# A change to a kernel

A Trainium2 kernel in raw Bass. Each change is traced through the code before it is run; then its result is given, and at the end why.

## The inputs

From the reference program:

~~~python
kernel_name = 'mk_seq_postln_d1_jaxref_r8_8416f4'
_drawn_inputs = setup_inputs
def setup_inputs(seed: int=0):
    np.random.seed(seed)
    _w = jnp.asarray
    def _L0_attn_setup():
        import jax, jax.numpy as jnp
        import numpy as np
        INFTY_APPROX = 1e+30
        ROTARY_BASE = 10000.0
        D_HEAD = 128
        def rope(x, base=ROTARY_BASE):
            *_, length, width = x.shape
            half = width // 2
            positions = jnp.arange(length)[:, None].astype(jnp.float32)
            ang_freqs = jnp.power(base, -jnp.arange(half) / half)[None, :]
            radians = positions * ang_freqs
            cos = jnp.cos(radians).astype(x.dtype)[None, None]
            sin = jnp.sin(radians).astype(x.dtype)[None, None]
            even, odd = jnp.split(x, 2, axis=-1)
            return jnp.concatenate([even * cos - odd * sin, even * sin + odd * cos], axis=-1)
        key = jax.random.key(seed)
        ks = jax.random.split(key, 5)
        B, T, M, H, D = (2, 256, 128, 8, D_HEAD)
        x = jax.random.normal(ks[0], (B, T, M), dtype=jnp.float32)
        scale = M ** (-0.5)
        wq = jax.random.normal(ks[1], (M, H, D), dtype=jnp.float32) * scale
        wk = jax.random.normal(ks[2], (M, H, D), dtype=jnp.float32) * scale
        wv = jax.random.normal(ks[3], (M, H, D), dtype=jnp.float32) * scale
        wo = jax.random.normal(ks[4], (H, D, M), dtype=jnp.float32) * scale
        return {'x': x, 'wq': wq, 'wk': wk, 'wv': wv, 'wo': wo}
    _L0_attn_in = _L0_attn_setup()
    def _L0_ffn_setup():
        import jax, jax.numpy as jnp
        import numpy as np
        EPS = 1e-12
        def rms_norm(t, gamma):
            n = jnp.maximum(jnp.linalg.norm(t, axis=-1, keepdims=True), EPS)
            scale = jnp.sqrt(jnp.asarray(t.shape[-1], t.dtype))
            return t / n * scale * gamma
        key = jax.random.key(seed)
        ks = jax.random.split(key, 4)
        b, s, d = (4, 512, 128)
        e, t = (8, 64)
        hidden = 4 * d
        return {'x': jax.random.normal(ks[0], (b, s, d), dtype=jnp.float32), 'gamma_x': jnp.ones((d,), dtype=jnp.float32), 'gamma_slot': jnp.ones((d,), dtype=jnp.float32), 'slot_embeds': jax.random.normal(ks[1], (e, t, d), dtype=jnp.float32), 'w1': jax.random.normal(ks[2], (d, hidden), dtype=jnp.float32) * (1.0 / np.sqrt(d)), 'w2': jax.random.normal(ks[3], (hidden, d), dtype=jnp.float32) * (1.0 / np.sqrt(hidden))}
    _L0_ffn_in = _L0_ffn_setup()
    _d = {'L0_attn_x': _L0_attn_in['x'], 'L0_attn_wq': _L0_attn_in['wq'], 'L0_attn_wk': _L0_attn_in['wk'], 'L0_attn_wv': _L0_attn_in['wv'], 'L0_attn_wo': _L0_attn_in['wo'], 'L0_ffn_gamma_x': _L0_ffn_in['gamma_x'], 'L0_ffn_gamma_slot': _L0_ffn_in['gamma_slot'], 'L0_ffn_slot_embeds': _L0_ffn_in['slot_embeds'], 'L0_ffn_w1': _L0_ffn_in['w1'], 'L0_ffn_w2': _L0_ffn_in['w2']}
    _x0 = _d['L0_attn_x']
    _d['L0_attn_x'] = jax.random.normal(jax.random.fold_in(jax.random.key(seed), 1), (8, 1024, 128), dtype=_x0.dtype)
    del _x0
    return _d
def setup_inputs(seed=0):
    import zlib
    import numpy as np
    out = dict(_drawn_inputs(seed))
    spreads = {'L0_ffn_gamma_x': (1.0, 0.2), 'L0_ffn_gamma_slot': (1.0, 0.2)}
    factors = {}
    for name, (base, spread) in spreads.items():
        noise = np.random.default_rng([zlib.crc32(name.encode()), seed]).standard_normal(out[name].shape)
        drawn = base * np.exp(spread * noise) if base else spread * noise
        out[name] = jnp.asarray(drawn.astype(out[name].dtype))
    for name, factor in factors.items():
        out[name] = (out[name] * factor).astype(out[name].dtype)
    return out
~~~

## The kernel

This version passes the check below. Parts that the changes do not touch are left out, as marked.

~~~python
from contextlib import ExitStack
import numpy as np
import concourse.bass as bass
from concourse import mybir
P = 128
BANK = 512
ALU = mybir.AluOpType
ACT = mybir.ActivationFunctionType
AX = mybir.AxisListType
F32 = mybir.dt.float32
F32R = mybir.dt.float32r
BF16 = mybir.dt.bfloat16
# ... lines 13 to 19 stand in the diff
    def sb(self, name, shape, dt):
        return self.ctx.enter_context(self.nc.sbuf_tensor(name, shape, dt))
    def ps(self, name, shape):
        return self.ctx.enter_context(self.nc.psum_tensor(name, shape, F32))
    def sem(self, name):
        return self.ctx.enter_context(self.nc.semaphore(name))
def matmul_split(pe, out, stat_hi, stat_lo, mov_hi, mov_lo, start, stop):
    pe.matmul(out, stat_hi, mov_hi, start=start, stop=False, skip_group_check=True)
    pe.matmul(out, stat_hi, mov_lo, start=False, stop=False, skip_group_check=True)
    return pe.matmul(out, stat_lo, mov_hi, start=False, stop=stop, skip_group_check=True)
def wait_apart(eng, sem, value, ticks):
    eng.wait_ge(sem, value)
    eng.sem_inc(ticks, 1)
def f32(ap):
    return ap.bitcast(F32)
def prepare_block(nc, x, wq, wk, wv, wo, w_split, x_split):
    B, T, M = x.shape
    H = wq.shape[1]
    NT = T // P
    with ExitStack() as ctx:
# ... lines 40 to 48 stand in the diff
        ident_made = s.sem("ident_made0")
# ... lines 50 to 58 stand in the diff
        @block.sync
        def _(sp):
            for i, w in enumerate((wq, wk, wv)):
                sp.dma_start(w_raw[:, i, :], w.rearrange("m h d -> m (h d)")).then_inc(w_landed, 16)
# ... lines 63 to 71 stand in the diff
            pool.wait_ge(ident_made, 1)
            pool.affine_select(out=ident[:, :], in_=ident[:, :], compare_op=ALU.not_equal, fill=1.0,
                               base=0, pattern=[[-1, P]], channel_multiplier=1).then_inc(ident_made, 1)
        @block.scalar
        def _(act):
            def load(b):
                act.dma_start(x_row[:, b % 2, :, :],
                              x[b, :, :].rearrange("(t p) m -> p t m", p=P)).then_inc(x_landed[b % 2], 16)
            load(0)
            load(1)
            act.wait_ge(wv_turned, 1)
            act.activation(wv_t[:, :, :], ps_w[:, 0, :].rearrange("p (h m) -> p h m", h=H),
                           ACT.Copy).then_inc(wv_copied, 1)
            for b in range(B):
                act.wait_ge(x_turned, b + 1)
# ... lines 87 to 100 stand in the diff
            for i, (hi, lo, scale) in enumerate(((WQ_HI, WQ_LO, 1.0 / P), (WK_HI, WK_LO, 1.0))):
                raw = w_raw[:, i, :].rearrange("p (h d) -> p h d", h=H)
                dve.tensor_scalar(w_out[:, :, hi, :], raw, scale, None, ALU.mult).then_inc(qk_split, 1)
                dve.wait_ge(qk_split, 2 * i + 1)
# ... lines 105 to 115 stand in the diff
                                  ALU.subtract).then_inc(x_lo, 1)
        @block.tensor
        def _(pe):
            pe.wait_ge(ident_made, 2)
            pe.wait_ge(w_landed, 64)
            for h in range(H):
                last = pe.transpose(ps_w[:, 0, h * P:(h + 1) * P], w_raw[:, 2, h * P:(h + 1) * P], ident[:, :])
            last.then_inc(wv_turned, 1)
            pe.wait_ge(wv_copied, 1)
            for h in range(H):
                last = pe.matmul(ps_w[:, 1, h * P:(h + 1) * P], wv_t[:, h, :],
                                 w_raw[:, 3, h * P:(h + 1) * P], start=True, stop=True)
            last.then_inc(wvo_made, 1)
            for b in range(B):
# ... lines 130 to 135 stand in the diff
def rope_tables(T, D):
    half = D // 2
    freq = np.power(np.float32(ROTARY_BASE), -np.arange(half, dtype=np.float32) / np.float32(half))
    ang = (np.arange(T, dtype=np.float32)[:, None] * freq.astype(np.float32)[None, :]).T
    cos, sin = np.cos(ang).astype(np.float32), np.sin(ang).astype(np.float32)
    return np.concatenate([cos, cos]), np.concatenate([-sin, sin])
SLOT_TILES = ((7,), (6,), (5,), (4,), (3, 2), (1, 0))
TILES = (7, 6, 5, 4, 3, 2, 1, 0)
TURN_BANKS = tuple(
    [(s, [(t, 0, 4)]) if half == 0 else (s, [(t, 4, t + 1)])
# ... lines 146 to 153 stand in the diff
    assert NT == 8 and H % 2 == 0
    width = {t: P * (t + 1) for t in TILES}
    p_at, at = {}, 0
    for t in TILES:
        p_at[t] = at
        at += width[t]
    stat_col = {t: i for i, t in enumerate(TILES)}
# ... lines 161 to 174 stand in the diff
        inv = s.sb("inv", [P, 2, NT], F32)
        ident = s.sb("ident1", [P, P], F32)
        ident_b = s.sb("ident_b", [P, P], BF16)
        mask_b = s.sb("mask_b", [P, P], BF16)
        zeros_b = s.sb("zeros_b", [P, BANK], BF16)
        ps_slot = s.ps("ps_slot", [P, 2, T])
        ps_turn = s.ps("ps_turn", [P, 2, BANK])
# ... lines 182 to 245 stand in the diff
            pool.memset(ident_b[:, :], 0.0).then_inc(consts, 1)
            pool.memset(mask_b[:, :], 0.0).then_inc(consts, 1)
            pool.memset(zeros_b[:, :], 0.0).then_inc(consts, 1)
            pool.memset(y_out[:, :], 0.0).then_inc(y_free, 1)
            pool.wait_ge(consts, 4)
            for m in (ident, ident_b):
                pool.affine_select(out=m[:, :], in_=m[:, :], compare_op=ALU.not_equal, fill=1.0,
# ... lines 253 to 255 left out
            def rotate(which, count):
                pool.wait_ge(rot_mul, count * 2)
                pool.tensor_tensor(unrot[which][:, :], unrot[which][:, :], swapped[which][:, :],
                                   ALU.add).then_inc(rot_sum, 1)
            def norm(head_no, par, slot_no):
                wait_apart(pool, inverted, head_no * 6 + slot_no + 1, ticks)
# ... lines 262 to 267 left out
            def head(head_no, par):
                norm(head_no, par, 0)
                norm(head_no, par, 1)
                norm(head_no, par, 2)
                norm(head_no, par, 3)
                rotate(0, head_no * 2 + 3)
                norm(head_no, par, 4)
                norm(head_no, par, 5)
                rotate(1, head_no * 2 + 4)
            with pool.Fori(0, B) as b:
                with pool.Fori(0, H // 2) as pair:
                    for par in range(2):
                        head(b * H + pair * 2 + par, par)
# ... lines 281 to 339 stand in the diff
                    for par in range(2):
                        head(b * H + pair * 2 + par, par)
                act.wait_ge(pv_done, b * H + H)
# ... lines 343 to 354 stand in the diff
                    dve.tensor_reduce(neg_max[:, par, c:c + 1], slot(fill, par)[:, i * BANK:i * BANK + width[t]],
                                      AX.X, ALU.max, negate=True).then_inc(maxed, 1)
            def invert(head_no, par, slot_no):
                dve.wait_ge(exped, head_no * 6 + slot_no + 1)
# ... lines 359 to 391 stand in the diff
                nxt = 1 - par
                rowmax(head_no, par, 0)
# ... lines 394 to 453 stand in the diff
                        out = slot(fill, par)[:, i * BANK + c0:i * BANK + c0 + n]
                        pe.matmul(out, q[:, 0, rows], k[:, 0, c0:c0 + n], start=True, stop=False,
                                  skip_group_check=True)
                        if c0 + n == width[t]:
                            pe.matmul(out[:, n - P:n], ident_b[:, :], mask_b[:, :], start=False, stop=False,
                                      skip_group_check=True)
                        pe.matmul(out, q[:, 0, rows], k[:, 1, c0:c0 + n], start=False, stop=False,
                                  skip_group_check=True)
                        last = pe.matmul(out, q[:, 1, rows], k[:, 0, c0:c0 + n], start=False, stop=True,
                                         skip_group_check=True)
                last.then_inc(filled, 1)
            def turn(head_no, par, slot_no):
                c = max(stat_col[t] for t in SLOT_TILES[slot_no])
                pe.wait_ge(normed, head_no * NT + c + 1)
# ... lines 468 to 474 stand in the diff
                            last = pe.transpose(ps_turn[:, bank, at:at + P],
# ... lines 476 to 527 stand in the diff
                    loads = b * (H // 2) + pair
                    head(heads, 0, loads * 32 + 32)
                    head(heads + 1, 1, loads * 32 + 64)
                pe.wait_ge(y_copied, b + 1)
                zero_y()
def ffn_block(nc, x, y_t, gamma_x, gamma_slot, slots, w1, w2, out):
    B, T, D = x.shape
    N = slots.shape[0] * slots.shape[1]
    F = w1.shape[1]
    NT, NC, FC = T // P, N // P, F // P
    assert D == P and N == BANK and F == BANK and NT == 8 and B % 2 == 0
    with ExitStack() as ctx:
# ... lines 540 to 567 left out
        inv = s.sb("inv1", [P, 4 + NT], F32)
# ... lines 569 to 582 left out
        w_landed, in_landed = s.sem("w_landed1"), s.sem("in_landed_f")
        consts, setup, se_norm = s.sem("consts1"), s.sem("setup"), s.sem("se_norm")
        ticks, dve_ticks = s.sem("ticks1"), s.sem("dve_ticks")
        filled, turned = s.sem("filled1"), s.sem("turned1")
# ... lines 587 to 590 left out
        turn_lo, zt_lo, z_lo = s.sem("turn_lo1"), s.sem("zt_lo"), s.sem("z_lo")
        slot_in_hi, slot_in_lo = s.sem("slot_in_hi"), s.sem("slot_in_lo")
        hid_lo, proc_lo = s.sem("hid_lo"), s.sem("proc_lo")
        exped, turn_hi = s.sem("exped1"), s.sem("turn_hi1")
# ... lines 595 to 600 left out
        FILLS = 14
        F_ROWS = (3, 4, 5, 6, 7, 8, 9, 10)
        F_H01, F_H23, F_A1, F_OUT, F_BACK, F_A2 = range(11, 17)
        def slot(fill):
            return ps_slot[:, (fill - 1) % 2, :]
# ... lines 606 to 609 left out
        def turn_view(bank_no, part):
            src = ps_turn[:, bank_no % 2, :].rearrange("p (j c) -> p j c", c=P)
# ... lines 612 to 618 left out
        def _(sp):
            def load(b):
                sp.dma_start(y_in[:, :], y_t[b, :, :]).then_inc(in_landed, 16)
                sp.dma_start(x_row[:, :, :], x[b, :, :].rearrange("(t p) m -> p t m", p=P)).then_inc(in_landed, 16)
            sp.dma_start(gammas[:, 0:1], gamma_x.rearrange("(p a) -> p a", a=1)).then_inc(w_landed, 16)
            sp.dma_start(gammas[:, 1:2], gamma_slot.rearrange("(p a) -> p a", a=1)).then_inc(w_landed, 16)
            sp.dma_start(se_raw[:, :, :], slots.rearrange("e t d -> (e t) d").rearrange("(c p) d -> p c d", p=P))\
              .then_inc(w_landed, 16)
            load(0)
            sp.dma_start(w1_raw[:, :], w1).then_inc(w_landed, 16)
            sp.dma_start(w2_raw[:, :, :], w2.rearrange("(c p) d -> p c d", p=P)).then_inc(w_landed, 16)
            def batch(b, ahead):
                if ahead:
                    sp.wait_ge(added, b * 2 + 1)
                    load(b + 1)
                sp.wait_ge(out_made, b * NT + NT)
# ... lines 635 to 639 left out
            sp.wait_ge(out_free, 16 * B + 1)
        @block.gpsimd
        def _(pool):
# ... lines 643 to 648 left out
            class Steps:
                at = 0
            def step(ins, base):
                Steps.at += 1
                ins.then_inc(ln_step, 1)
                wait_apart(pool, ln_step, base + Steps.at, ticks)
# ... lines 655 to 672 left out
            def norm_rows(b, i):
                wait_apart(pool, inverted, b * 12 + i + 1, ticks)
                _, row = row_tile(i, 1)
                pool.tensor_scalar(row, row, inv[:, i:i + 1], 1.0, ALU.mult, ALU.mult).then_inc(normed, 1)
# ... lines 677 to 687 left out
            def batch(b, par, ahead):
# ... lines 689 to 706 left out
        def _(act):
            def exp(b, k):
                for i in ROW_SLOTS[k]:
                    act.wait_ge(maxed, b * 12 + i + 1)
                    src, row = row_tile(i, F_ROWS[k])
                    last = act.activation(row, src, ACT.Exp, bias=neg_max[:, i:i + 1], accum_out=sums[:, i:i + 1])
                last.then_inc(exped, 1)
            def split_turn(b, bank_no):
                act.wait_ge(turned, b * 16 + bank_no + 2)
                dst, src = turn_view(bank_no, 0)
# ... lines 717 to 725 left out
            def batch(b, ahead):
# ... lines 727 to 748 left out
                for c in range(FC):
                    fill = (F_H01, F_H23)[c // 2]
# ... lines 751 to 770 left out
        def _(dve):
# ... lines 772 to 807 left out
            def rowmax(b, k):
                dve.wait_ge(filled, b * FILLS + F_ROWS[k])
                for i in ROW_SLOTS[k]:
                    src, _ = row_tile(i, F_ROWS[k])
                    dve.tensor_reduce(neg_max[:, i:i + 1], src, AX.X, ALU.max, negate=True).then_inc(maxed, 1)
            def invert(b, k):
                dve.wait_ge(exped, b * 8 + k + 1)
                for i in ROW_SLOTS[k]:
                    dve.reciprocal(inv[:, i:i + 1], sums[:, i:i + 1]).then_inc(inverted, 1)
            def split_turn(b, bank_no):
                dve.wait_ge(turn_hi, b * 16 + bank_no + 1)
                dst, src = turn_view(bank_no, 1)
                dve.tensor_tensor(dst, src, f32(turn_view(bank_no, 0)[0]), ALU.subtract).then_inc(turn_lo, 1)
            dve.wait_ge(in_landed, 32)
# ... lines 822 to 824 left out
            def batch(b, par, ahead):
# ... lines 826 to 829 left out
                for k in range(2, 8):
# ... lines 831 to 834 left out
                    if k == 6:
# ... lines 836 to 839 left out
                        dve.scalar_tensor_tensor(slot_in[:, 1, :], ps_acc[:, 0, :], gammas[:, 0:1],
                                                 f32(slot_in[:, 0, :]), ALU.mult, ALU.subtract).then_inc(slot_in_lo, 1)
                split_turn(b, 12)
                split_turn(b, 13)
                for c in range(FC):
                    dve.wait_ge(hid_hi, b * FC + c + 1)
                    dve.tensor_tensor(hid_s[:, 1, c, :], hid[:, c, :], f32(hid_s[:, 0, c, :]),
                                      ALU.subtract).then_inc(hid_lo, 1)
                split_turn(b, 14)
                split_turn(b, 15)
                if ahead:
                    dve.wait_ge(in_landed, b * 32 + 64)
                    add_stats(b * FILLS + F_A1, F_A1, x_row, res, 0, b * 2 + 2, stats_b)
                dve.wait_ge(proc_hi, b + 1)
                dve.tensor_tensor(proc[:, 1, :], ps_acc[:, 1, :], f32(proc[:, 0, :]), ALU.subtract).then_inc(proc_lo, 1)
# ... lines 855 to 865 left out
        def _(pe):
            pe.wait_ge(consts, 3)
            def transposes(src, fill):
                for t in range(NT):
                    last = pe.transpose(slot(fill)[:, t * P:(t + 1) * P], src(t), ident[:, :])
                last.then_inc(filled, 1)
            def rows(k):
                for i in ROW_SLOTS[k]:
                    dst, _ = row_tile(i, F_ROWS[k])
                    if i < 4:
                        own = slice(i * P, (i + 1) * P)
                        for c in range(2):
                            cols = slice(c * BANK, (c + 1) * BANK)
# ... lines 879 to 884 left out
                last.then_inc(filled, 1)
            def turn(b, k):
                for n, i in enumerate(ROW_SLOTS[k]):
                    pe.wait_ge(normed, b * 12 + i + 1)
                    _, row = row_tile(i, 1)
                    for half in range(len(ROW_SLOTS[k]) % 2 + 1):
                        bank_no = 2 * k + n + half
                        pe.wait_ge(turn_lo, b * 16 + bank_no + 1)
# ... lines 893 to 896 left out
            pe.wait_ge(in_landed, 32)
# ... lines 898 to 904 left out
            def batch(b, ahead):
# ... lines 906 to 910 left out
                for k in range(2, 6):
                    pe.wait_ge(exped, b * 8 + k - 1)
                    rows(k)
                    turn(b, k - 1)
                pe.wait_ge(turn_lo, b * 16 + 8 + 2)
# ... lines 916 to 920 left out
                for k in range(6, 8):
                    pe.wait_ge(exped, b * 8 + k - 1)
                    rows(k)
                    turn(b, k - 1)
                for c in range(FC):
                    fill = (F_H01, F_H23)[c // 2]
                    if c % 2 == 0:
                        pe.wait_ge(exped, b * 8 + 7 + c // 2)
# ... lines 929 to 934 left out
                    if c % 2 == 1:
                        last.then_inc(filled, 1)
                turn(b, 7)
                if ahead:
                    pe.wait_ge(in_landed, b * 32 + 64)
# ... lines 940 to 949 left out
                pe.wait_ge(turn_lo, b * 16 + 16 + 2)
                pe.wait_ge(gelued, b * FC + FC)
                for h in range(2):
                    cols = slice(h * BANK, (h + 1) * BANK)
# ... lines 954 to 957 left out
                last.then_inc(filled, 1)
# ... lines 959 to 965 left out
            with pe.Fori(0, B - 1) as b:
                batch(b, True)
            batch(B - 1, False)
# ... lines 969 to 976 stand in the diff
    ffn_block(nc, x, y_t, gamma_x, gamma_slot, slots, w1, w2, out)
_INS = ["L0_attn_x", "L0_attn_wq", "L0_attn_wk", "L0_attn_wv", "L0_attn_wo", "L0_ffn_gamma_x",
        "L0_ffn_gamma_slot", "L0_ffn_slot_embeds", "L0_ffn_w1", "L0_ffn_w2"]
def kernel(**inputs):
# ... lines 981 to 983 left out
    arrays = {f"in_{name}": np.ascontiguousarray(inputs[name]) for name in _INS}
# ... lines 985 to 992 left out
~~~

## The check

Each version is built for the chip and then run in the instruction-level simulator with its race detector on. The run must end, and the outputs must be finite and agree with the reference within bounds. A version can fail by a data race, a semaphore race, a deadlock, NaN or inf, wrong values, a read of memory that it has not written, or a refusal by the build. The simulator fills memory that was never written with NaN and refuses most reads of bytes that still belong to an earlier tile.

## Change 1, to the kernel above

~~~diff
--- before.py
+++ after.py
@@ -13,7 +13,10 @@
 ROTARY_BASE = 10000.0
 MASKED = -1e30
 LN_EPS = 1e-5
-WQ_HI, WQ_LO, WK_HI, WK_LO, WVO_HI, WVO_LO = range(6)
+WQ_HI, WQ_LO, WK_HI, WK_LO, WVO = range(5)
+NW = 5
+X_HI, X_LO, X_WHOLE = range(3)
+NX = 3
 class Scope:
     def __init__(self, nc, ctx):
         self.nc, self.ctx = nc, ctx
@@ -40,9 +43,11 @@
         s = Scope(nc, ctx)
         w_raw = s.sb("w_raw", [P, 4, H * P], F32)
         wv_t = s.sb("wv_t", [P, H, P], F32)
-        w_out = s.sb("w_out", [P, H, 6, P], F32R)
+        w_out = s.sb("w_out", [P, H, 4, P], F32R)
+        wvo = s.sb("wvo", [P, H, P], F32)
         x_row = s.sb("x_row", [P, 2, NT, M], F32)
         x_out = s.sb("x_out", [P, 2, 2, T], F32R)
+        x_whole = s.sb("x_whole", [P, 2, T], F32)
         ident = s.sb("ident0", [P, P], F32)
         ps_w = s.ps("ps_w", [P, 2, H * P])
         ps_x = s.ps("ps_x", [P, 2, T])
@@ -50,9 +55,9 @@
         w_landed = s.sem("w_landed")
         qk_split = s.sem("qk_split")
         wv_turned, wv_copied = s.sem("wv_turned"), s.sem("wv_copied")
-        wvo_made, wvo_copied, wvo_split = s.sem("wvo_made"), s.sem("wvo_copied"), s.sem("wvo_split")
+        wvo_made, wvo_copied = s.sem("wvo_made"), s.sem("wvo_copied")
         x_landed = [s.sem(f"x_landed{i}") for i in range(2)]
-        x_turned, x_hi, x_lo = s.sem("x_turned"), s.sem("x_hi"), s.sem("x_lo")
+        x_turned, x_hi, x_lo, x_copied = s.sem("x_turned"), s.sem("x_hi"), s.sem("x_lo"), s.sem("x_copied")
         x_stored = [s.sem(f"x_stored{i}") for i in range(2)]
         w_stored = s.sem("w_stored")
         block = ctx.enter_context(nc.Block())
@@ -63,9 +68,11 @@
             sp.dma_start(w_raw[:, 3, :].rearrange("p (h m) -> p h m", h=H),
                          wo.rearrange("h d m -> d h m")).then_inc(w_landed, 16)
             sp.wait_ge(qk_split, 4)
-            sp.wait_ge(wvo_split, 1)
-            sp.dma_start(w_split.rearrange("h m s d -> m h s d"), f32(w_out[:, :, :, :])).then_inc(w_stored, 16)
-            sp.wait_ge(w_stored, 16)
+            out = w_split.rearrange("h m s d -> m h s d")
+            sp.dma_start(out[:, :, 0:WVO, :], f32(w_out[:, :, :, :])).then_inc(w_stored, 16)
+            sp.wait_ge(wvo_copied, 1)
+            sp.dma_start(out[:, :, WVO, :], wvo[:, :, :]).then_inc(w_stored, 16)
+            sp.wait_ge(w_stored, 32)
         @block.gpsimd
         def _(pool):
             pool.memset(ident[:, :], 0.0).then_inc(ident_made, 1)
@@ -87,14 +94,16 @@
                 if b + 2 < B:
                     load(b + 2)
                 if b >= 2:
-                    act.wait_ge(x_stored[b % 2], 16 * (b // 2))
+                    act.wait_ge(x_stored[b % 2], 32 * (b // 2))
                 act.activation(x_out[:, b % 2, 0, :], ps_x[:, b % 2, :], ACT.Copy).then_inc(x_hi, 1)
+                act.activation(x_whole[:, b % 2, :], ps_x[:, b % 2, :], ACT.Copy).then_inc(x_copied, 1)
                 act.wait_ge(x_lo, b + 1)
-                act.dma_start(x_split[b, :, :, :], f32(x_out[:, b % 2, :, :])).then_inc(x_stored[b % 2], 16)
-                if b == B - 1:
-                    act.dma_start(x_split[B, :, :, :], f32(x_out[:, b % 2, :, :])).then_inc(x_stored[b % 2], 16)
-            act.wait_ge(x_stored[0], 16 * (B // 2))
-            act.wait_ge(x_stored[1], 16 * (B // 2 + 1))
+                act.wait_ge(x_copied, b + 1)
+                for at in (b, B) if b == B - 1 else (b,):
+                    act.dma_start(x_split[at, :, 0:X_WHOLE, :], f32(x_out[:, b % 2, :, :])).then_inc(x_stored[b % 2], 16)
+                    act.dma_start(x_split[at, :, X_WHOLE, :], x_whole[:, b % 2, :]).then_inc(x_stored[b % 2], 16)
+            act.wait_ge(x_stored[0], 32 * (B // 2))
+            act.wait_ge(x_stored[1], 32 * (B // 2 + 1))
         @block.vector
         def _(dve):
             dve.wait_ge(w_landed, 64)
@@ -105,11 +114,7 @@
                 dve.scalar_tensor_tensor(w_out[:, :, lo, :], raw, scale, f32(w_out[:, :, hi, :]),
                                          ALU.mult, ALU.subtract).then_inc(qk_split, 1)
             dve.wait_ge(wvo_made, 1)
-            made = ps_w[:, 1, :].rearrange("p (h m) -> p h m", h=H)
-            dve.tensor_copy(w_out[:, :, WVO_HI, :], made).then_inc(wvo_copied, 1)
-            dve.wait_ge(wvo_copied, 1)
-            dve.tensor_tensor(w_out[:, :, WVO_LO, :], made, f32(w_out[:, :, WVO_HI, :]),
-                              ALU.subtract).then_inc(wvo_split, 1)
+            dve.tensor_copy(wvo[:, :, :], ps_w[:, 1, :].rearrange("p (h m) -> p h m", h=H)).then_inc(wvo_copied, 1)
             for b in range(B):
                 dve.wait_ge(x_hi, b + 1)
                 dve.tensor_tensor(x_out[:, b % 2, 1, :], ps_x[:, b % 2, :], f32(x_out[:, b % 2, 0, :]),
@@ -130,6 +135,7 @@
                 pe.wait_ge(x_landed[b % 2], 16 * (b // 2 + 1))
                 if b >= 2:
                     pe.wait_ge(x_lo, b - 1)
+                    pe.wait_ge(x_copied, b - 1)
                 for t in range(NT):
                     last = pe.transpose(ps_x[:, b % 2, t * P:(t + 1) * P], x_row[:, b % 2, t, :], ident[:, :])
                 last.then_inc(x_turned, 1)
@@ -146,8 +152,11 @@
      for s, t in enumerate((7, 6, 5, 4)) for half in range(2)]
     + [(4, [(3, 0, 4)]), (4, [(2, 0, 3)]), (5, [(1, 0, 2), (0, 0, 1)])])
 NB_TURN = len(TURN_BANKS)
-BANKS_G1 = 8
+BANKS_HIGH = 8
 FILLS = 9
+F_V0 = 3
+F_S7, F_S6, F_Q, F_S5, F_K, F_S4, F_S32, F_V, F_S10, F_S7_NEXT, F_S6_NEXT = range(4, 15)
+SCORE_FILLS = (F_S7, F_S6, F_S5, F_S4, F_S32, F_S10)
 def attention_block(nc, w_split, x_split, rope_c, rope_s, y_t, B, H, T):
     NT = T // P
     D = P
@@ -161,14 +170,16 @@
     with ExitStack() as ctx:
         s = Scope(nc, ctx)
         rope = s.sb("rope", [P, 2, T], F32)
-        w_in = [s.sb(f"w_in{i}", [P, 6, D], F32R) for i in range(2)]
+        w_in = [s.sb(f"w_in{i}", [P, 4, D], F32R) for i in range(2)]
+        wvo_in = [s.sb(f"wvo_in{i}", [P, D], F32) for i in range(2)]
         x_in = [s.sb(f"x_in{i}", [P, 2, T], F32R) for i in range(2)]
+        xw_in = [s.sb(f"xw_in{i}", [P, T], F32) for i in range(2)]
         qk = [[s.sb(f"{n}{i}", [P, 2, T], F32R) for n in "qk"] for i in range(2)]
-        v_in = [s.sb(f"v{i}", [P, 2, T], F32R) for i in range(2)]
+        v_in = [s.sb(f"v{i}", [P, T], F32) for i in range(2)]
         unrot = [s.sb(f"unrot_{n}", [P, T], F32) for n in "qk"]
         swapped = [s.sb(f"swapped_{n}", [P, T], F32) for n in "qk"]
         probs = s.sb("probs", [P, at], F32)
-        pt = [s.sb("pt_low", [P, 2, 4, BANK], F32R), s.sb("pt_high", [P, 2, 8, BANK], F32R)]
+        pt = [s.sb("pt_low", [P, 4, BANK], F32), s.sb("pt_high", [P, 8, BANK], F32)]
         y_out = s.sb("y_out", [P, T], F32)
         neg_max = s.sb("neg_max", [P, 2, NT], F32)
         sums = s.sb("sums", [P, 2, NT], F32)
@@ -182,64 +193,73 @@
         ps_y = s.ps("ps_y", [P, 2, BANK])
         consts, ticks = s.sem("consts"), s.sem("ticks")
         rope_landed = s.sem("rope_landed")
-        in_landed = [s.sem(f"in_landed{i}") for i in range(2)]
+        w_landed = [s.sem(f"w_landed{i}") for i in range(2)]
+        x_landed = [s.sem(f"x_landed_a{i}") for i in range(2)]
         filled = s.sem("filled")
         turned = s.sem("turned")
-        y_zeroed = s.sem("y_zeroed")
         pv_done = s.sem("pv_done")
         maxed = s.sem("maxed")
         inverted = s.sem("inverted")
-        v_lo, rot_mul, qk_lo, turn_lo = s.sem("v_lo"), s.sem("rot_mul"), s.sem("qk_lo"), s.sem("turn_lo")
+        v_copied, rot_mul, qk_lo = s.sem("v_copied"), s.sem("rot_mul"), s.sem("qk_lo")
         exped = s.sem("exped")
-        v_hi, qk_raw, qk_hi, turn_hi = s.sem("v_hi"), s.sem("qk_raw"), s.sem("qk_hi"), s.sem("turn_hi")
+        qk_raw, qk_hi, turn_copied = s.sem("qk_raw"), s.sem("qk_hi"), s.sem("turn_copied")
         y_copied, y_free = s.sem("y_copied"), s.sem("y_free")
         normed = s.sem("normed")
         rot_sum = s.sem("rot_sum")
         swap_landed = [s.sem(f"swap_landed_{n}") for n in "qk"]
-        F_S7, F_S6, F_V, F_S5, F_Q, F_S4, F_K, F_S32, F_S10 = range(3, 12)
         def slot(fill, par):
             return ps_slot[:, (fill + par * FILLS - 1) % 2, :]
-        def turn_views(bank_no, par, part):
+        def turn_views(bank_no, par):
             at = 0
             bank = (bank_no + par * NB_TURN) % 2
             for t, j0, j1 in TURN_BANKS[bank_no][1]:
                 c = (t % 4) * P
                 src = ps_turn[:, bank, at:at + (j1 - j0) * P].rearrange("p (j c) -> p j c", c=P)
-                yield pt[t // 4][:, part, j0:j1, c:c + P], src
+                yield pt[t // 4][:, j0:j1, c:c + P], src
                 at += (j1 - j0) * P
         block = ctx.enter_context(nc.Block())
         @block.sync
         def _(sp):
-            sp.dma_start(rope[:, 0, :], rope_c).then_inc(rope_landed, 16)
-            sp.dma_start(rope[:, 1, :], rope_s).then_inc(rope_landed, 16)
-            def load(w_head, x_batch, par):
-                sp.dma_start(f32(w_in[par][:, :, :]), w_split[w_head, :, :, :]).then_inc(in_landed[par], 16)
-                sp.dma_start(f32(x_in[par][:, :, :]), x_split[x_batch, :, :, :]).then_inc(in_landed[par], 16)
+            def load_w(head, par):
+                sp.dma_start(f32(w_in[par][:, :, :]), w_split[head, :, 0:WVO, :]).then_inc(w_landed[par], 16)
+                sp.dma_start(wvo_in[par][:, :], w_split[head, :, WVO, :]).then_inc(w_landed[par], 16)
+            def load_x(batch, par):
+                sp.dma_start(f32(x_in[par][:, :, :]), x_split[batch, :, 0:X_WHOLE, :]).then_inc(x_landed[par], 16)
+                sp.dma_start(xw_in[par][:, :], x_split[batch, :, X_WHOLE, :]).then_inc(x_landed[par], 16)
             def swap(which, raw_count):
                 sp.wait_ge(qk_raw, raw_count)
                 for half in range(2):
                     sp.dma_start(swapped[which][64 * half:64 * half + 64, :],
                                  unrot[which][64 - 64 * half:128 - 64 * half, :]).then_inc(swap_landed[which], 16)
-            load(0, 0, 0)
-            load(1, 0, 1)
+            load_w(0, 0)
+            load_x(0, 0)
+            sp.dma_start(rope[:, 0, :], rope_c).then_inc(rope_landed, 16)
+            sp.dma_start(rope[:, 1, :], rope_s).then_inc(rope_landed, 16)
+            load_w(1, 1)
+            load_x(0, 1)
             swap(0, 1)
             swap(1, 2)
             def head(head_no, par, next_w, next_x):
-                sp.wait_ge(filled, head_no * FILLS + F_V)
-                load(next_w, next_x, par)
+                sp.wait_ge(filled, head_no * FILLS + F_S6)
+                load_w(next_w, par)
+                if next_x is None:
+                    sp.sem_inc(x_landed[par], 32)
+                else:
+                    load_x(next_x, par)
                 swap(0, head_no * 2 + 3)
                 swap(1, head_no * 2 + 4)
             with sp.Fori(0, B) as b:
                 with sp.Fori(0, H // 2 - 1) as pair:
                     for par in range(2):
-                        head(b * H + pair * 2 + par, par, pair * 2 + 2 + par, b)
+                        head(b * H + pair * 2 + par, par, pair * 2 + 2 + par, None)
                 for par in range(2):
                     head(b * H + (H - 2 + par), par, par, b + 1)
                 sp.wait_ge(y_copied, b + 1)
                 sp.dma_start(y_t[b, :, :], y_out[:, :]).then_inc(y_free, 16)
             sp.wait_ge(y_free, 16 * B + 1)
             for par in range(2):
-                sp.wait_ge(in_landed[par], 32 * (B * H // 2 + 1))
+                sp.wait_ge(w_landed[par], 32 * (B * H // 2 + 1))
+                sp.wait_ge(x_landed[par], 32 * (B * H // 2 + 1))
         @block.gpsimd
         def _(pool):
             pool.memset(ident[:, :], 0.0).then_inc(consts, 1)
@@ -281,59 +301,53 @@
         @block.scalar
         def _(act):
             def exp(head_no, par, slot_no):
-                fill = (F_S7, F_S6, F_S5, F_S4, F_S32, F_S10)[slot_no]
                 for i, t in enumerate(SLOT_TILES[slot_no]):
                     c = stat_col[t]
                     act.wait_ge(maxed, head_no * NT + c + 1)
-                    src = slot(fill, par)[:, i * BANK:i * BANK + width[t]]
+                    src = slot(SCORE_FILLS[slot_no], par)[:, i * BANK:i * BANK + width[t]]
                     last = act.activation(probs[:, p_at[t]:p_at[t] + width[t]], src, ACT.Exp,
                                           bias=neg_max[:, par, c:c + 1], accum_out=sums[:, par, c:c + 1])
                 last.then_inc(exped, 1)
-            def raw(which, fill_no, par, fill, count):
+            def raw(which, fill_no, fill, par):
                 act.wait_ge(filled, fill_no)
-                if count is not None:
-                    act.wait_ge(qk_lo, count)
                 act.activation(unrot[which][:, :], slot(fill, par), ACT.Copy).then_inc(qk_raw, 1)
             def split_hi(which, par, count):
                 act.wait_ge(rot_sum, count)
                 act.activation(qk[par][which][:, 0, :], unrot[which][:, :], ACT.Copy).then_inc(qk_hi, 1)
-            def v_split_hi(head_no, par):
-                act.wait_ge(filled, head_no * FILLS + F_V)
-                for h in range(2):
-                    cols = slice(h * BANK, (h + 1) * BANK)
-                    act.activation(v_in[par][:, 0, cols], slot(F_V, par)[:, cols], ACT.Copy).then_inc(v_hi, 1)
-            def turn_split_hi(head_no, par, bank_no):
+            def copy_turn(head_no, par, bank_no):
                 act.wait_ge(turned, head_no * NB_TURN + bank_no + 1)
-                for dst, src in turn_views(bank_no, par, 0):
+                for dst, src in turn_views(bank_no, par):
                     last = act.activation(dst, src, ACT.Copy)
-                last.then_inc(turn_hi, 1)
-            raw(0, 1, 0, 1, None)
-            raw(1, 2, 0, 2, None)
+                last.then_inc(turn_copied, 1)
+            act.sem_inc(turn_copied, 2)
+            raw(0, 1, 1, 0)
+            raw(1, 2, 2, 0)
             split_hi(0, 0, 1)
             split_hi(1, 0, 2)
             def head(head_no, par):
                 nxt = 1 - par
                 exp(head_no, par, 0)
                 exp(head_no, par, 1)
-                v_split_hi(head_no, par)
-                turn_split_hi(head_no, par, 0)
-                turn_split_hi(head_no, par, 1)
+                act.wait_ge(qk_lo, head_no * 2 + 1)
+                raw(0, head_no * FILLS + F_Q, F_Q, par)
+                copy_turn(head_no, par, 0)
+                copy_turn(head_no, par, 1)
                 exp(head_no, par, 2)
-                turn_split_hi(head_no, par, 2)
-                turn_split_hi(head_no, par, 3)
-                raw(0, head_no * FILLS + F_Q, par, F_Q, head_no * 2 + 1)
-                turn_split_hi(head_no, par, 4)
-                turn_split_hi(head_no, par, 5)
+                copy_turn(head_no, par, 2)
+                copy_turn(head_no, par, 3)
+                act.wait_ge(qk_lo, head_no * 2 + 2)
+                raw(1, head_no * FILLS + F_K, F_K, par)
                 exp(head_no, par, 3)
-                raw(1, head_no * FILLS + F_K, par, F_K, head_no * 2 + 2)
-                turn_split_hi(head_no, par, 6)
-                turn_split_hi(head_no, par, 7)
+                copy_turn(head_no, par, 4)
+                copy_turn(head_no, par, 5)
                 exp(head_no, par, 4)
+                copy_turn(head_no, par, 6)
+                copy_turn(head_no, par, 7)
                 exp(head_no, par, 5)
                 split_hi(0, nxt, head_no * 2 + 3)
-                turn_split_hi(head_no, par, 8)
-                turn_split_hi(head_no, par, 9)
-                turn_split_hi(head_no, par, 10)
+                copy_turn(head_no, par, 8)
+                copy_turn(head_no, par, 9)
+                copy_turn(head_no, par, 10)
                 split_hi(1, nxt, head_no * 2 + 4)
             with act.Fori(0, B) as b:
                 with act.Fori(0, H // 2) as pair:
@@ -343,12 +357,11 @@
                 act.wait_ge(y_free, b * 16 + 1)
                 act.activation(y_out[:, :].rearrange("p (g c) -> p g c", g=2), ps_y[:, :, :],
                                ACT.Copy).then_inc(y_copied, 1)
-            exp(B * H, 0, 0)
         @block.vector
         def _(dve):
             dve.wait_ge(rope_landed, 32)
             def rowmax(head_no, par, slot_no):
-                fill = (F_S7, F_S6, F_S5, F_S4, F_S32, F_S10)[slot_no]
+                fill = SCORE_FILLS[slot_no]
                 dve.wait_ge(filled, head_no * FILLS + fill)
                 for i, t in enumerate(SLOT_TILES[slot_no]):
                     c = stat_col[t]
@@ -359,33 +372,24 @@
                 c = stat_col[SLOT_TILES[slot_no][0]]
                 n = len(SLOT_TILES[slot_no])
                 dve.reciprocal(inv[:, par, c:c + n], sums[:, par, c:c + n]).then_inc(inverted, 1)
-            def rotate_mul_first(which, count):
+            def rotate_mul_cos(which, count):
                 dve.wait_ge(swap_landed[which], count * 32)
                 dve.tensor_tensor(unrot[which][:, :], unrot[which][:, :], rope[:, 0, :], ALU.mult).then_inc(rot_mul, 1)
-            def rotate_mul_second(which):
+            def rotate_mul_sin(which):
                 dve.tensor_tensor(swapped[which][:, :], swapped[which][:, :], rope[:, 1, :],
                                   ALU.mult).then_inc(rot_mul, 1)
             def split_lo(which, par, count):
                 dve.wait_ge(qk_hi, count)
                 dve.tensor_tensor(qk[par][which][:, 1, :], unrot[which][:, :], f32(qk[par][which][:, 0, :]),
                                   ALU.subtract).then_inc(qk_lo, 1)
-            def v_split_lo(head_no, par):
-                for h in range(2):
-                    dve.wait_ge(v_hi, head_no * 2 + h + 1)
-                    cols = slice(h * BANK, (h + 1) * BANK)
-                    dve.tensor_tensor(v_in[par][:, 1, cols], slot(F_V, par)[:, cols], f32(v_in[par][:, 0, cols]),
-                                      ALU.subtract).then_inc(v_lo, 1)
-            def turn_split_lo(head_no, par, bank_no):
-                dve.wait_ge(turn_hi, head_no * NB_TURN + bank_no + 1)
-                for (dst, src), (hi, _) in zip(turn_views(bank_no, par, 1), turn_views(bank_no, par, 0)):
-                    last = dve.tensor_tensor(dst, src, f32(hi), ALU.subtract)
-                last.then_inc(turn_lo, 1)
-            for par in range(2):
-                dve.memset(inv[:, par, :], 0.0).then_inc(turn_lo, 1)
-            dve.wait_ge(turn_lo, 2)
-            for which in range(2):
-                rotate_mul_first(which, 1)
-                rotate_mul_second(which)
+            def copy_v(fill_no, fill, par, v_par):
+                dve.wait_ge(filled, fill_no)
+                dve.tensor_copy(v_in[v_par][:, :], slot(fill, par)).then_inc(v_copied, 1)
+            rotate_mul_cos(0, 1)
+            rotate_mul_sin(0)
+            copy_v(F_V0, F_V0, 0, 0)
+            rotate_mul_cos(1, 1)
+            rotate_mul_sin(1)
             split_lo(0, 0, 1)
             split_lo(1, 0, 2)
             def head(head_no, par):
@@ -394,60 +398,44 @@
                 rowmax(head_no, par, 1)
                 invert(head_no, par, 0)
                 invert(head_no, par, 1)
-                v_split_lo(head_no, par)
-                turn_split_lo(head_no, par, 0)
-                turn_split_lo(head_no, par, 1)
                 rowmax(head_no, par, 2)
-                turn_split_lo(head_no, par, 2)
                 invert(head_no, par, 2)
-                turn_split_lo(head_no, par, 3)
-                turn_split_lo(head_no, par, 4)
-                turn_split_lo(head_no, par, 5)
+                rotate_mul_cos(0, head_no + 2)
                 rowmax(head_no, par, 3)
-                rotate_mul_first(0, head_no + 2)
+                rotate_mul_sin(0)
                 invert(head_no, par, 3)
-                rotate_mul_second(0)
-                turn_split_lo(head_no, par, 6)
-                turn_split_lo(head_no, par, 7)
                 rowmax(head_no, par, 4)
+                invert(head_no, par, 4)
+                copy_v(head_no * FILLS + F_V, F_V, par, nxt)
+                rotate_mul_cos(1, head_no + 2)
                 rowmax(head_no, par, 5)
-                invert(head_no, par, 4)
-                rotate_mul_first(1, head_no + 2)
+                rotate_mul_sin(1)
                 invert(head_no, par, 5)
-                rotate_mul_second(1)
                 split_lo(0, nxt, head_no * 2 + 3)
-                turn_split_lo(head_no, par, 8)
-                turn_split_lo(head_no, par, 9)
-                turn_split_lo(head_no, par, 10)
                 split_lo(1, nxt, head_no * 2 + 4)
             with dve.Fori(0, B) as b:
                 with dve.Fori(0, H // 2) as pair:
                     for par in range(2):
                         head(b * H + pair * 2 + par, par)
-            rowmax(B * H, 0, 0)
         @block.tensor
         def _(pe):
             pe.wait_ge(consts, 7)
-            def project(which, w_par, in_count, fill, par, free_sem, free_count):
-                pe.wait_ge(in_landed[w_par], in_count)
-                if free_sem is not None:
-                    pe.wait_ge(free_sem, free_count)
+            def project_qk(which, w_par, fill, par):
                 hi, lo = ((WQ_HI, WQ_LO), (WK_HI, WK_LO))[which]
                 for c in range(2):
                     cols = slice(c * BANK, (c + 1) * BANK)
                     last = matmul_split(pe, slot(fill, par)[:, cols], w_in[w_par][:, hi, :], w_in[w_par][:, lo, :],
                                         x_in[w_par][:, 0, cols], x_in[w_par][:, 1, cols], True, True)
                 last.then_inc(filled, 1)
-            def project_v(w_par, fill, par, free_count):
-                pe.wait_ge(exped, free_count)
+            def project_v(w_par, fill, par):
                 for t in range(NT):
                     cols = slice(t * P, (t + 1) * P)
-                    last = matmul_split(pe, slot(fill, par)[:, cols], x_in[w_par][:, 0, cols], x_in[w_par][:, 1, cols],
-                                        w_in[w_par][:, WVO_HI, :], w_in[w_par][:, WVO_LO, :], True, True)
+                    last = pe.matmul(slot(fill, par)[:, cols], xw_in[w_par][:, cols], wvo_in[w_par][:, :],
+                                     start=True, stop=True)
                 last.then_inc(filled, 1)
-            def scores(of_par, tiles, fill, par):
+            def scores(of_par, slot_no, fill, par):
                 q, k = qk[of_par]
-                for i, t in enumerate(tiles):
+                for i, t in enumerate(SLOT_TILES[slot_no]):
                     rows = slice(t * P, (t + 1) * P)
                     for c0 in range(0, width[t], BANK):
                         n = min(BANK, width[t] - c0)
@@ -468,7 +456,7 @@
                 for bank_no, (from_slot, parts) in enumerate(TURN_BANKS):
                     if from_slot != slot_no:
                         continue
-                    pe.wait_ge(turn_lo, head_no * NB_TURN + bank_no + 1)
+                    pe.wait_ge(turn_copied, head_no * NB_TURN + bank_no + 1)
                     bank, at = (bank_no + par * NB_TURN) % 2, 0
                     for t, j0, j1 in parts:
                         for j in range(j0, j1):
@@ -476,52 +464,61 @@
                                                 probs[:, p_at[t] + j * P:p_at[t] + (j + 1) * P], ident[:, :])
                             at += P
                     last.then_inc(turned, 1)
-            def weigh(par, g):
-                for j in range(4 * g + 4):
+            def weigh(par, g, j_first, j_end):
+                for j in range(j_first, j_end):
                     c0 = max(0, j - 4 * g) * P
-                    keys = slice(j * P, (j + 1) * P)
-                    last = matmul_split(pe, ps_y[:, g, c0:BANK], v_in[par][:, 0, keys], v_in[par][:, 1, keys],
-                                        pt[g][:, 0, j, c0:BANK], pt[g][:, 1, j, c0:BANK], False, False)
+                    last = pe.matmul(ps_y[:, g, c0:BANK], v_in[par][:, j * P:(j + 1) * P], pt[g][:, j, c0:BANK],
+                                     start=False, stop=False, skip_group_check=True)
                 return last
             def zero_y():
                 for g in range(2):
                     pe.matmul(ps_y[:, g, :], zeros_b[:, 0:P], zeros_b[:, :], start=True, stop=False,
                               skip_group_check=True)
-            project(0, 0, 32, 1, 0, None, 0)
-            project(1, 0, 32, 2, 0, None, 0)
+            pe.wait_ge(w_landed[0], 32)
+            pe.wait_ge(x_landed[0], 32)
+            project_qk(0, 0, 1, 0)
+            project_qk(1, 0, 2, 0)
+            pe.wait_ge(qk_raw, 1)
+            project_v(0, F_V0, 0)
             pe.wait_ge(qk_lo, 2)
-            scores(0, (7,), F_S7, 0)
-            scores(0, (6,), F_S6, 0)
-            project_v(0, F_V, 0, 1)
+            scores(0, 0, F_S7, 0)
+            pe.wait_ge(v_copied, 1)
+            scores(0, 1, F_S6, 0)
             zero_y()
-            def head(head_no, par, next_in):
+            def head(head_no, par, inputs):
                 nxt = 1 - par
+                pe.wait_ge(w_landed[nxt], inputs)
+                pe.wait_ge(x_landed[nxt], inputs)
+                pe.wait_ge(exped, head_no * 6 + 1)
+                project_qk(0, nxt, F_Q, par)
                 turn(head_no, par, 0)
                 pe.wait_ge(exped, head_no * 6 + 2)
-                scores(par, (5,), F_S5, par)
+                scores(par, 2, F_S5, par)
                 turn(head_no, par, 1)
-                project(0, nxt, next_in, F_Q, par, v_lo, head_no * 2 + 2)
+                pe.wait_ge(qk_raw, head_no * 2 + 3)
+                project_qk(1, nxt, F_K, par)
+                pe.wait_ge(exped, head_no * 6 + 3)
+                scores(par, 3, F_S4, par)
                 turn(head_no, par, 2)
-                pe.wait_ge(exped, head_no * 6 + 3)
-                scores(par, (4,), F_S4, par)
-                project(1, nxt, next_in, F_K, par, qk_raw, head_no * 2 + 3)
+                pe.wait_ge(qk_raw, head_no * 2 + 4)
+                scores(par, 4, F_S32, par)
+                pe.wait_ge(exped, head_no * 6 + 4)
+                project_v(nxt, F_V, par)
                 turn(head_no, par, 3)
-                pe.wait_ge(exped, head_no * 6 + 4)
-                scores(par, (3, 2), F_S32, par)
-                pe.wait_ge(qk_raw, head_no * 2 + 4)
-                scores(par, (1, 0), F_S10, par)
-                pe.wait_ge(turn_lo, head_no * NB_TURN + 2 + BANKS_G1)
-                weigh(par, 1)
+                pe.wait_ge(exped, head_no * 6 + 5)
+                scores(par, 5, F_S10, par)
+                pe.wait_ge(turn_copied, head_no * NB_TURN + 2 + BANKS_HIGH)
+                weigh(par, 1, 0, 4)
                 turn(head_no, par, 4)
                 turn(head_no, par, 5)
+                weigh(par, 1, 4, 8)
                 pe.wait_ge(qk_lo, head_no * 2 + 4)
-                pe.wait_ge(exped, head_no * 6 + 5)
-                scores(nxt, (7,), F_S10 + 1, par)
+                pe.wait_ge(v_copied, head_no + 2)
+                scores(nxt, 0, F_S7_NEXT, par)
                 pe.wait_ge(exped, head_no * 6 + 6)
-                scores(nxt, (6,), F_S10 + 2, par)
-                pe.wait_ge(turn_lo, head_no * NB_TURN + 2 + NB_TURN)
-                weigh(par, 0).then_inc(pv_done, 1)
-                project_v(nxt, F_S10 + 3, par, head_no * 6 + 7)
+                scores(nxt, 1, F_S6_NEXT, par)
+                pe.wait_ge(turn_copied, head_no * NB_TURN + 2 + NB_TURN)
+                weigh(par, 0, 0, 4).then_inc(pv_done, 1)
             with pe.Fori(0, B) as b:
                 with pe.Fori(0, H // 2) as pair:
                     heads = b * H + pair * 2
@@ -969,8 +966,8 @@
 def build(nc, x, wq, wk, wv, wo, gamma_x, gamma_slot, slots, w1, w2, rope_c, rope_s, out):
     B, T, M = x.shape
     H = wq.shape[1]
-    w_split = nc.dram_tensor("w_split", (H, M, 6, P), F32, kind="Internal").ap()
-    x_split = nc.dram_tensor("x_split", (B + 1, M, 2, T), F32, kind="Internal").ap()
+    w_split = nc.dram_tensor("w_split", (H, M, NW, P), F32, kind="Internal").ap()
+    x_split = nc.dram_tensor("x_split", (B + 1, M, NX, T), F32, kind="Internal").ap()
     y_t = nc.dram_tensor("y_t", (B, M, T), F32, kind="Internal").ap()
     prepare_block(nc, x, wq, wk, wv, wo, w_split, x_split)
     attention_block(nc, w_split, x_split, rope_c, rope_s, y_t, B, H, T)
~~~

### Trace

1. Hunks in order.
 - Constants: WVO becomes one plane (NW=5); x gains X_WHOLE (NX=3).
 - Prepare buffers: `w_out` 4 planes, new `wvo`, `x_whole`; new semaphore `x_copied`, `wvo_split` gone.
 - Prepare SP: two weight stores on `w_stored`.
 - Prepare ACT: a second copy out of `ps_x`, two stores per batch on `x_stored`.
 - Prepare DVE: one `wvo` copy. Prepare PE: added `x_copied` wait.
 - Attention: fill numbers 1 to 14; plain F32 `v_in`, `pt`, `xw_in`, `wvo_in`; `in_landed` split into `w_landed`/`x_landed`; `sem_inc` on `x_landed` and `turn_copied`; reordered ACT, DVE and PE heads.
 - Build: DRAM shapes NW and NX.

2. Weight stores. `out[:, :, 0:WVO, :]` takes the 4 planes after `qk_split` 4; the WVO plane goes out after `wvo_copied` 1. Two DMAs add 16 each and the wait is 32, the full sum. `wvo` is written by DVE from `ps_w[:, 1]` after `wvo_made`. Shapes [P,H,4,P] and [P,H,P] match.

3. `x_stored` counts. Each batch adds 32. At b=2 the wait is 32, so both stores of b=0 have landed before `x_out` and `x_whole` are rewritten; at b=6 it is 96, three batches. With B=8, buffer 0 ends at 128 = 32*4; buffer 1 has 128 plus 32 for plane B, 160 = 32*5. Both match the tail waits.

4. Who touches `ps_x[:, b % 2, :]`? PE writes it, with `x_lo` and `x_copied` at b-1 closing reuse: for b=2 both are 1, so batch 0's readers are done. ACT then issues
 `act.activation(x_out[...], ps_x[:, b % 2, :], ACT.Copy).then_inc(x_hi, 1)` and directly
 `act.activation(x_whole[...], ps_x[:, b % 2, :], ACT.Copy).then_inc(x_copied, 1)`.
 DVE runs `dve.wait_ge(x_hi, b + 1)` and then `dve.tensor_tensor(x_out[:, b % 2, 1, :], ps_x[:, b % 2, :], ...)`.
 Is DVE ordered against the second activation? At b=0, `x_hi` reaches 1 when the first copy finishes. That releases DVE, while ACT has nothing to wait on before its second copy. DVE has no wait on `x_copied`, and ACT's `wait_ge(x_lo, b + 1)` comes after the second copy. Nothing orders them.

5. Does it matter when both only read? `ps_x` is [P, 2, T] with T=1024 F32: 4 KiB, two banks, per half. Both instructions sweep all 128 partitions and the same two banks. The Trainium skill, on PSUM, states that two engines on one bank and quadrant collide, ScalarE read with VectorE read included, and that colliding readers mostly get wrong data. The same pair recurs for every b up to 7.

6. Does the old code permit such pairs? The old V split incremented `v_hi` per half, so DVE read bank 0 while ACT read bank 1. In the score slots tile i sits at `i * BANK`, and `exp` waits on `maxed` per tile, so simultaneous ACT and DVE reads fall in separate banks. The old `ps_x` path had one ACT read, then DVE's after `x_hi`. The overlap in step 4 is new.

7. Attention slots. Fill f uses (f + 9*par - 1) % 2, so each fill replaces the one two earlier. Start: V0(3) over 1 waits `qk_raw` 1; S7(4) over 2 waits `qk_lo` 2, which follows both raw copies; S6(5) over V0 waits `v_copied` 1. Head: Q(6) over S7 needs `exped` 1; S5(7) needs 2; K(8) over Q needs `qk_raw` 3; S4(9) needs `exped` 3; S32(10) needs `qk_raw` 4; V(11) needs `exped` 4; S10(12) needs 5; S7_NEXT(13) over V needs `v_copied` head+2; S6_NEXT(14) needs `exped` 6. Every predecessor is covered, and nine fills per head agree with FILLS; a middle head h only adds 9h.

8. `x_landed` with `sp.sem_inc(x_landed[par], 32)`: can it meet a wait meant for a DMA? SP first waits for `filled` at F_S6 of the head. That fill follows PE's wait on the earlier value and the projections from those inputs. PE then waits 32 on parity 1, 64 on parity 0, and so on; the last value is 32*(B*H/2+1), matching one initial load plus B*H/2 increments.

9. `turn_copied` starts at 2 through ACT's `sem_inc`. Bank n waits head*11+n+1, meaning copy n-2 is done, which frees its parity bank. Bank 10 waits 11, copies 0 to 8. Its ACT copy 8 follows `exp` 5 and `split_hi(0)`; the latter needs only `rot_sum` from Pool, whose norm 3 and rotate 0 depend on earlier DVE work. PE has issued S10 before this, so no cycle appears.

10. Single `pt` and alternating `v_in`: the next head's turns come after the last `weigh` in PE order, and matmuls complete in program order per the Trainium skill's TensorE page. `copy_v` into `v_in[nxt]` waits for V's fill, later than the preceding head's last `weigh`. `weigh(par, 1, ...)` waits 2+8, covering all high banks; group 0 waits 2+11. Operands of the new matmuls are F32 on both sides, in SBUF.

11. The removed `inv` memset: each column is written by `invert` before `inverted` releases `norm`. The body of `norm` is partly left out, so its exact columns are not visible; no finding rests there.

12. Weighing. The attention rewrite traces clean on the printed lines. The prepare block has an unordered ACT/DVE pair on the same two `ps_x` banks, released by one increment, from the first batch onward. It comes earlier than anything else suspect. The remaining doubt is whether the detector reports read against read. The forecast is a PSUM bank conflict between the `x_whole` copy and DVE's subtract.

Verdict before the run: it fails with a data race (chance of passing: 21 in 100).

### Result

The version failed with a data race.

~~~text
PsumBankConflict: PSUM bank conflict (core 0): DVE READ(ps_x) and the earlier Activation READ(ps_x) both use PSUM bank 4, partitions 0-31, and nothing orders them: the earlier instruction is Activation instruction #6 and engine DVE is only synchronized with Activation instructions through #5.
Prior Instruction I-77 : ACT Activation out=[dt.float32@x_whole_set:[[2048, 128], [1, 1024]]] in=[dt.float32@ps_x_set:[[2048, 128], [1, 1024]], 0, 1, 0] func=ActivationFunctionType.Copy  update:S[x_copied]++1
Current Instruction I-158 : DVE TensorTensor wait:S[x_hi]>=1 out=[dt.float32r@x_out_set+1024:[[4096, 128], [1, 1024]]] in=[dt.float32@ps_x_set:[[2048, 128], [1, 1024]], dt.float32@x_out_set:[[4096, 128], [1, 1024]]] op=AluOpType.subtract  update:S[x_lo]++1
~~~

## Trying a fix

Step 4 found this fault, and step 5 its reach. I-77 is the `x_whole` copy, I-158 the subtract released by `x_hi` alone; both read bank 4 at b=0. A repair must hold DVE until `x_copied` reaches b + 1, which `x_hi` cannot show.

~~~diff
--- before.py
+++ after.py
@@ -118,4 +118,5 @@
             for b in range(B):
                 dve.wait_ge(x_hi, b + 1)
+                dve.wait_ge(x_copied, b + 1)
                 dve.tensor_tensor(x_out[:, b % 2, 1, :], ps_x[:, b % 2, :], f32(x_out[:, b % 2, 0, :]),
                                   ALU.subtract).then_inc(x_lo, 1)
~~~

`x_copied` at b + 1 means that the second copy of batch b is complete, so both ACT reads of the half precede the subtract. No cycle arises: ACT makes that copy before its wait on `x_lo`, and the count rises once per batch. The risk lies behind this fault: the rewritten attention schedule has not run yet, and its left-out Pool lines and the mixed increments of `x_landed` remain. On the printed lines they hold. Chance of passing: 82 in 100.

The patched version passed the check.

The pass confirms that the added `x_copied` wait closes the fault, and that nothing else in the rewritten schedule fails the check; the patched version was not run on a chip. It cures the fault and gives up only the overlap of the `x_whole` copy with the subtract, which was the fault itself. A wait on `x_copied` in DVE is not the only possible repair, although the text before the run says that a repair must have it. Another place is the order of the two activations: with the `x_out` copy second, `x_hi` would follow both reads.

## Why change 1 failed

The deciding rule is in the PSUM page of the Trainium skill: two engines may not use one bank and quadrant at the same time, reads against reads included. Where the reads overlap, the page reports `PSUM_COLLISION` and mostly wrong data for ScalarE-read with VectorE-read. This kernel was not run on a chip. Before the change ACT read the `ps_x` half once per batch, and that read had ended before `x_hi` released DVE.

The trace in hindsight. Step 4 decided it, and step 5 added the bank arithmetic and the read-against-read rule. The counts in steps 3, 7 and 9 hold when recounted: 32 and 96 for `x_stored` at b=2 and b=6, final 128 and 160, fills 6 to 14 making nine per head, and bank 10 waiting on copies 0 to 8. Step 11 touches the partly left-out `norm` body and says so. The doubt in step 12, whether the detector reports read against read, is settled: it does. The attention rewrite, traced clean in steps 7 to 10, stands unchanged in the patched version, which passed.

To carry over. When a second ScalarE read of a PSUM region is added after the one whose semaphore releases VectorE's read of the same banks, check that a wait orders the added read and VectorE's read, in either direction; two engines that read one bank and quadrant at the same time still conflict.
